# A change to a kernel

A Trainium2 kernel in raw Bass. Each change is traced through the code before it is run; then its result is given, and at the end why.

## The inputs

From the reference program:

~~~python
kernel_name = 'mk_seq_preln_d2_jaxref_r8_2a11ef'
~~~

The reference program's inputs, by name, type and shape:

~~~text
L0_attn_x: float32 [1, 1024, 256]
L0_attn_Wq: float32 [256, 256]
L0_attn_bq: float32 [256]
L0_attn_Wk: float32 [256, 256]
L0_attn_bk: float32 [256]
L0_attn_Wv: float32 [256, 256]
L0_attn_bv: float32 [256]
L0_attn_Wo: float32 [256, 256]
L0_attn_bo: float32 [256]
L0_ffn_wq_gate: int32 [704, 256]
L0_ffn_s_gate: float32 [704]
L0_ffn_wq_up: int32 [704, 256]
L0_ffn_s_up: float32 [704]
L0_ffn_wq_down: int32 [256, 704]
L0_ffn_s_down: float32 [256]
L1_attn_Wq: float32 [256, 256]
L1_attn_Wk: float32 [256, 256]
L1_attn_Wv: float32 [256, 256]
L1_attn_Wo: float32 [256, 256]
L1_ffn_gate_w: float32 [256, 768]
L1_ffn_up_w: float32 [256, 768]
L1_ffn_down_w: float32 [768, 256]
L1_ffn_gate_scale: float32 [768]
L1_ffn_up_scale: float32 [768]
L1_ffn_down_scale: float32 [256]
~~~

## The kernel

This version passes the check below. Parts that the changes do not touch are left out, as marked.

~~~python
from contextlib import ExitStack
import numpy as np
import concourse.bass as bass
from concourse import mybir
P = 128
T, C = 1024, 256
NH, HD = 16, 16
HID0, HID1 = 704, 768
NT = T // P
CH = 512
NC = T // CH
CJ = C // P
G = 4
NG = NH // G
TPC = CH // P
LAYERS = 2
HT = 6
NEG = -3.0e38
EPS = 1e-5
ZERO_POINT = 128.0
SCALE = float(HD) ** -0.5
F32, BF16, FP16, I32 = mybir.dt.float32, mybir.dt.bfloat16, mybir.dt.float16, mybir.dt.int32
ALU = mybir.AluOpType
ACT = mybir.ActivationFunctionType
AX_X = mybir.AxisListType.X
Q_PARTS = (0, 0, 0, 1, 1, 2)
K_PARTS = (2, 0, 1, 0, 1, 0)
QK_ROWS = len(Q_PARTS) * HD
ALIBI_ROWS = (3, 0)
MAX_ROWS = 2
K_MAX = [QK_ROWS + a for a in ALIBI_ROWS]
K_EXP = [k + MAX_ROWS for k in K_MAX]
def qk_job(n):
    return n // (2 * NC), n // 2 % NC, n % 2
N_QK = CJ * NC * 2
def hid_rows(layer, ht):
    return min(P, (HID0, HID1)[layer] - ht * P)
def ring_a_jobs():
    jobs = []
    for L in range(LAYERS):
        jobs += [("xnT", L, t) for t in range(NT)]
        jobs += [("v", L, t) for t in range(NT)]
        if L == 0:
            jobs += [("w1T", m) for m in range(4)]
            jobs += [(w, k) for w in ("gateT", "upT", "downT") for k in range(HT // 2)]
        jobs += [("onT", L, t) for t in range(NT)]
        if L == 0:
            jobs += [("ffnT", L, t) for t in range(NT)]
        jobs += [("gate", L, c, ht) for c in range(NC) for ht in range(HT)]
    return jobs
def ring_b_jobs():
    jobs = []
    for L in range(LAYERS):
        jobs += [("qk", L, n) for n in range(N_QK)]
        if L == 0:
            jobs.append(("bias",))
        for t in range(NT + 2):
            if t < NT:
                jobs.append(("on", L, t))
            if t >= 2:
                jobs.append(("wo", L, t - 2))
        if L == 1:
            jobs += [("ffnT", L, t) for t in range(NT)]
        jobs += [("up", L, c, ht) for c in range(NC) for ht in range(HT)]
        jobs += [("down", L, t) for t in range(NT)]
    return jobs
A_AT = {job: n for n, job in enumerate(ring_a_jobs())}
B_AT = {job: n for n, job in enumerate(ring_b_jobs())}
def max_items(c):
    items = []
    if c > 0:
        items += [(qt, 0, (h,), 0, CH * c) for qt in range(TPC) for h in range(G)]
    for qt in reversed(range(TPC)):
        keys = P * (qt + 1)
        per = CH // keys
        items += [(qt, 1, tuple(range(h, h + per)), CH * c, keys) for h in range(0, G, per)]
    return items
M_BANKS = 3
T_LAG = 2
LEAD = 42
TURN_AHEAD = 5
V_FIRST = 5
PV_LAG = 1
RATIO = 4.4
def attention_order():
    entries = []
    waiting = []
    for cg in range(NC * NG):
        for n, it in enumerate(max_items(cg % NC)):
            entries.append(("max", cg, it))
            if waiting and n == T_LAG:
                entries.append(("turn", waiting.pop()))
        waiting.append(cg)
    entries.append(("turn", waiting.pop()))
    order, done = [], 0
    def upto(n):
        nonlocal done
        while done < min(n, len(entries)):
            order.append(entries[done])
            done += 1
# ... lines 101 to 118 left out
def exp_steps():
    return [(cg, kt) for cg in range(NC * NG) for kt in range(TPC * (cg % NC + 1))]
STEPS = exp_steps()
ORDER = attention_order()
N_MAX = sum(e[0] in ("max", "turn") for e in ORDER)
LAST_STEP = {cg: max(s for s, x in enumerate(STEPS) if x[0] == cg) for cg in range(NC * NG)}
def step_span(s):
    cg, kt = STEPS[s]
    g, c = cg // NC, cg % NC
    return g, c, kt, max(kt * P - c * CH, 0), kt * P >= c * CH
# ... lines 129 to 141 left out
def two_layer_kernel(nc, a, out, tail):
    with ExitStack() as ctx:
        def sb(name, shape, dt):
            return ctx.enter_context(nc.sbuf_tensor(name, shape, dt))
        def sem(name):
            return ctx.enter_context(nc.semaphore(name))
        ps = ctx.enter_context(nc.psum_tensor("ps", [P, 8, CH], F32))
        x = sb("x", [P, NT, C], F32)
        xn = sb("xn", [P, NT, C], F32)
        xnT = sb("xnT", [P, CJ, T], F32)
# ... lines 152 to 155 left out
        kS = sb("kS", [P, NH, T], BF16)
# ... lines 157 to 186 left out
        mv = sb("mv", [P, NT, 2], F32)
        ve = sb("ve", [P, NT], F32)
        rstd = sb("rstd", [P, NT], F32)
# ... lines 190 to 197 left out
        qk_dram = nc.dram_tensor("qk_scratch", [LAYERS, 2, C, len(Q_PARTS), T], BF16, kind="Internal").ap()
        m_dram = nc.dram_tensor("m_scratch", [LAYERS, NC * NG, MAX_ROWS * G * TPC, P], BF16, kind="Internal").ap()
# ... lines 200 to 207 left out
        a_full, a_free = sem("a_full"), sem("a_free")
        b_full, b_free = sem("b_full"), sem("b_free")
# ... lines 210 to 213 left out
        stats_done, rstd_done, xn_done = sem("stats_done"), sem("rstd_done"), sem("xn_done")
        rstd_step = sem("rstd_step")
# ... lines 216 to 222 left out
        ones_k = sem("ones_k")
        ffn0_w, ffn0_d = sem("ffn0_w"), sem("ffn0_d")
        w8_exp, w8_round, w8_step = sem("w8_exp"), sem("w8_round"), sem("w8_step")
# ... lines 226 to 233 left out
        N_STEP = len(STEPS)
        def attn_w(L, m):
            return w0[:, m] if L == 0 else w1T[:, m]
        @block.sync
        def _(sp):
# ... lines 239 to 246 left out
            for m, n in enumerate(("gate", "up")):
                s = a[f"L0_ffn_s_{n}"]
                sp.dma_start(s0[:, m, 0:full], s[0:full * P].rearrange("(k p) -> p k", p=P)).then_inc(ffn0_in, 16)
                sp.dma_start(s0[0:HID0 - full * P, m, full:full + 1], s[full * P:HID0].unsqueeze(1)).then_inc(ffn0_in, 16)
                w = a[f"L0_ffn_wq_{n}"]
                sp.dma_start(g0[:, m, 0:full].bitcast(I32), w[0:full * P].rearrange("(k p) i -> p k i", p=P)).then_inc(ffn0_in, 16)
                sp.dma_start(g0[0:HID0 - full * P, m, full].bitcast(I32), w[full * P:HID0]).then_inc(ffn0_in, 16)
            sp.dma_start(sd0[:], a["L0_ffn_s_down"].rearrange("(j p) -> p j", p=P)).then_inc(ffn0_in, 16)
            sp.dma_start(d0[:, :, :].bitcast(I32), a["L0_ffn_wq_down"].rearrange("(j p) i -> p j i", p=P)).then_inc(ffn0_in, 16)
            sp.dma_start(kS[QK_ROWS:K_EXP[0], :, :], tail).then_inc(tail_in, 16)
            for m, n in enumerate(("Wq", "Wk", "Wv", "Wo")):
                sp.dma_start(w1r[:, m], a[f"L1_attn_{n}"].rearrange("(j p) i -> p j i", p=P)).then_inc(w1_in, 16)
            def save(L, k):
                mt, c, w = qk_job(k)
                for part, done in enumerate((hi_done, mid_done, lo_done)):
                    rows = [r for r, stands in enumerate((Q_PARTS, K_PARTS)[w]) if stands == part]
                    apart = rows[1] - rows[0] if len(rows) > 1 else 1
                    sp.wait_ge(done, L * N_QK + k + 1)
                    sp.dma_start(qk_dram[L, w, mt * P:(mt + 1) * P, rows[0]:rows[-1] + 1:apart, c * CH:(c + 1) * CH],
                                 parts[:, k % 4, part].unsqueeze(1).to_broadcast([P, len(rows), CH])).then_inc(saved[k % 4], 16)
            def spread(L, k):
                mt, c, w = qk_job(k)
                sp.wait_ge(saved[k % 4], 16 * 3 * (2 * L + k // 4 + 1))
                src = qk_dram[L, w, mt * P:(mt + 1) * P, :, c * CH:(c + 1) * CH]
                sp.dma_start((qS, kS)[w][0:QK_ROWS, mt * NH // CJ:(mt + 1) * NH // CJ, c * CH:(c + 1) * CH],
                             src.rearrange("(h d) r t -> (d r) h t", d=HD)).then_inc(stacked[k], 16)
            def spread_max(L, cg):
                g, c = cg // NC, cg % NC
                n = L * NC * NG + cg
                sp.wait_ge(mT_done, n + 1)
                sp.dma_start(m_dram[L, cg], mT[:, cg % 2, :]).then_inc(m_saved, 16)
                sp.wait_ge(m_saved, 16 * (n + 1))
                dst = qS[K_MAX[L]:K_EXP[L], g * G:(g + 1) * G, c * CH:(c + 1) * CH]
                sp.dma_start(dst, m_dram[L, cg].rearrange("(s h t) q -> s h (t q)", s=MAX_ROWS, h=G)).then_inc(m_stacked[cg % 2], 16)
# ... lines 281 to 302 left out
        def _(pool):
            k = [0]
            def chain(ins):
                ins.then_inc(consts_step, 1)
                k[0] += 1
                pool.wait_ge(consts_step, k[0])
            nc.gpsimd.memset(nhalf[:], -0.5)
            nc.gpsimd.memset(ident[:], 0.0)
# ... lines 311 to 313 left out
            for m in (ident, identb):
                nc.gpsimd.affine_select(out=m[:], in_=m[:], compare_op=ALU.not_equal, fill=1.0, base=0,
                                        pattern=[[-1, P]], channel_multiplier=1)
            nc.gpsimd.affine_select(out=mask_q[:], in_=mask_q[:], compare_op=ALU.is_ge, fill=NEG, base=0,
                                    pattern=[[-1, P]], channel_multiplier=1)
            nc.gpsimd.affine_select(out=mask_k[:], in_=mask_k[:], compare_op=ALU.is_ge, fill=NEG, base=0,
                                    pattern=[[1, P]], channel_multiplier=-1).then_inc(consts, 1)
            def rstd_of(n):
                half = slice(4 * (n % 2), 4 * (n % 2) + 4)
                pool.wait_ge(stats_done, n + 1)
                nc.gpsimd.tensor_scalar(ve[:, half], mv[:, half, 1], EPS, None, ALU.add).then_inc(rstd_step, 1)
                pool.wait_ge(rstd_step, n + 1)
                nc.gpsimd.tensor_tensor(rstd[:, half], ve[:, half], nhalf[:, half], ALU.pow).then_inc(rstd_done, 1)
            rstd_of(0)
            rstd_of(1)
            pool.wait_ge(rstd_done, 2)
            chain(nc.gpsimd.memset(qS[QK_ROWS:QK_ROWS + ALIBI_ROWS[0], :, :], 1.0))
            nc.gpsimd.memset(v1[:, :, :, HD:2 * HD], 1.0).then_inc(consts, 1)
            pool.wait_ge(ffn0_in, 16 * 10)
            for m in range(2):
                for ht in range(HT):
                    r = hid_rows(0, ht)
                    w = g0[0:r, m, ht]
                    if m * HT + ht and (r < P or ht == 0):
                        pool.wait_ge(ffn0_w, m * HT + ht)
                    nc.gpsimd.tensor_scalar(w, w.bitcast(I32), -ZERO_POINT, s0[0:r, m, ht:ht + 1], ALU.add, ALU.mult).then_inc(ffn0_w, 1)
            pool.wait_ge(ffn0_w, 2 * HT)
            for j in range(CJ):
                nc.gpsimd.tensor_scalar(d0[:, j], d0[:, j].bitcast(I32), -ZERO_POINT, sd0[:, j:j + 1], ALU.add, ALU.mult).then_inc(ffn0_w, 1)
            pool.wait_ge(xn_done, NT)
            pool.wait_ge(bo_done, 1)
            for t in range(NT):
                nc.gpsimd.tensor_tensor(x[:, t], x[:, t], bo[:], ALU.add).then_inc(x_biased, 1)
            rstd_of(2)
            rstd_of(3)
            pool.wait_ge(b_full, B_AT["on", 0, 0] + 1)
            pool.wait_ge(rstd_done, 4)
            nc.gpsimd.memset(kS[K_MAX[1]:K_EXP[1], :, :], 1.0).then_inc(ones_k, 1)
            pool.wait_ge(ones_k, 1)
            pool.wait_ge(ffn1s_in, 16 * 3)
            pool.wait_ge(b_full, B_AT["wo", 0, NT - 1] + 1)
            w8_src = [a["L1_ffn_gate_w"].rearrange("(j p) i -> p j i", p=P),
                      a["L1_ffn_up_w"].rearrange("(j p) i -> p j i", p=P),
                      a["L1_ffn_down_w"].rearrange("(k p) i -> p k i", p=P)]
            for n in range(3):
                if n == 2:
                    rstd_of(4)
                    rstd_of(5)
                if n:
                    pool.wait_ge(w8_round, n)
                pool.dma_start(w8.rearrange("p (j i) -> p j i", j=w8_src[n].shape[1]), w8_src[n]).then_inc(w8_in, 16)
                pool.wait_ge(w8_exp, n + 1)
                chain(nc.gpsimd.tensor_scalar(w8m, w8m, 2.0 ** -6, 1.5 * 2.0 ** 20, ALU.max, ALU.mult))
                chain(nc.gpsimd.tensor_tensor(w8, w8, w8m, ALU.add))
                chain(nc.gpsimd.tensor_tensor(w8, w8, w8m, ALU.subtract))
                chain(nc.gpsimd.tensor_scalar(w8m, w8, 0.55 * 2.0 ** 120, 0.0, ALU.mult, ALU.mult))
                if n < 2:
                    dst = gu1[:, n].rearrange("p j i -> p (j i)")
                    nc.gpsimd.tensor_tensor(dst, w8, w8m, ALU.add).then_inc(w8_round, 1)
                else:
                    dst = d1[:, :, :].rearrange("p k i -> p (k i)")
                    chain(nc.gpsimd.tensor_tensor(dst, w8, w8m, ALU.add))
                    for ht in range(HT):
                        ins = nc.gpsimd.tensor_tensor(d1[:, ht], d1[:, ht], sd1[:], ALU.mult)
                    ins.then_inc(w8_round, 1)
            rstd_of(6)
            rstd_of(7)
        @block.tensor
        def _(pe):
            def take_a(job):
                n = A_AT[job]
                if n >= 4:
                    pe.wait_ge(a_free, n - 3)
                return ps[:, n % 4]
            def take_b(job):
                n = B_AT[job]
                if n >= 4:
                    pe.wait_ge(b_free, n - 3)
                return ps[:, 4 + n % 4]
            def projection_v(L, t):
                bank = take_a(("v", L, t))
                for j in range(CJ):
                    mmi = nc.tensor.matmul(bank[:, 0:C], xnT[:, j, t * P:(t + 1) * P], attn_w(L, 2)[:, j, :],
                                           start=j == 0, stop=j == CJ - 1)
                mmi.then_inc(a_full, 1)
            def ln_transposes(job, ln, L, take, full):
                for t in range(NT):
                    bank = take((job, L, t))
                    pe.wait_ge(xn_done, ln * NT + t + 1)
                    for j in range(CJ):
                        mmi = nc.tensor.transpose(bank[:, j * P:(j + 1) * P], xn[:, t, j * P:(j + 1) * P], ident[:])
                    mmi.then_inc(full, 1)
            def turn_w1(m):
                bank = take_a(("w1T", m))
                if m == 0:
                    pe.wait_ge(w1_in, 16 * 4)
                for jo in range(CJ):
                    for ji in range(CJ):
                        mmi = nc.tensor.transpose(bank[:, ji * C + jo * P:ji * C + (jo + 1) * P],
                                                  w1r[:, m, jo, ji * P:(ji + 1) * P], ident[:])
                mmi.then_inc(a_full, 1)
            def turn_gate_up(m, k):
                bank = take_a((("gateT", "upT")[m], k))
                pe.wait_ge(ffn0_w, m * HT + 2 * k + 2)
                for i in range(2):
                    r = hid_rows(0, 2 * k + i)
                    for j in range(CJ):
                        mmi = nc.tensor.transpose(bank[:, j * C + i * P:j * C + i * P + r],
                                                  g0[0:r, m, 2 * k + i, j * P:(j + 1) * P], ident[0:r, 0:r])
                mmi.then_inc(a_full, 1)
            def turn_down(k):
                bank = take_a(("downT", k))
                pe.wait_ge(ffn0_w, 2 * HT + CJ)
                for i in range(2):
                    r = hid_rows(0, 2 * k + i)
                    for j in range(CJ):
                        mmi = nc.tensor.transpose(bank[0:r, i * C + j * P:i * C + (j + 1) * P],
                                                  d0[:, j, (2 * k + i) * P:(2 * k + i) * P + r], ident[:])
                mmi.then_inc(a_full, 1)
            def side_job(L, n):
                if n < NT:
                    projection_v(L, n)
                elif L == 0 and n < NT + 4:
                    turn_w1(n - NT)
                elif L == 0 and n < NT + 4 + HT:
                    turn_gate_up((n - NT - 4) // (HT // 2), (n - NT - 4) % (HT // 2))
                elif L == 0 and n < NT + 4 + HT + HT // 2:
                    turn_down(n - NT - 4 - HT)
            def max_scores(L, n, cg, item):
                g, c = cg // NC, cg % NC
                qt, part, heads, key0, keys = item
                bank = ps[:, 4 + n % M_BANKS]
                q0 = c * CH + qt * P
                for i, h in enumerate(heads):
                    span = bank[:, i * keys:(i + 1) * keys]
                    mmi = nc.tensor.matmul(span, qS[0:K_MAX[L], g * G + h, q0:q0 + P],
                                           kS[0:K_MAX[L], g * G + h, key0:key0 + keys], start=True, stop=part == 0)
                    if part == 1:
                        mmi = nc.tensor.matmul(span[:, keys - P:keys], identb[:], mask_q[:], start=False, stop=True)
                mmi.then_inc(m_full, 1)
# ... lines 454 to 466 left out
            def times_v(L, s):
                g, c, kt, off, _ = step_span(s)
                cg = STEPS[s][0]
                n = L * N_STEP + s
                pe.wait_ge(s_free, 2 * (n + 1))
                if kt == 0 and L * NC * NG + cg >= 1:
                    pe.wait_ge(o_taken, L * NC * NG + cg)
                bank = ps[:, 7]
                for h in range(G):
                    mmi = nc.tensor.matmul(bank[32 * h:32 * h + 32, off:CH], v1[:, kt, g * G + h, :],
                                           prob[:, n % 3, h, off:CH], start=kt == 0, stop=s == LAST_STEP[cg])
                mmi.then_inc(pv_done, 1)
            def attention(L):
                m_n = L * N_MAX
                pe.wait_ge(b_free, B_AT["on", L, 0])
                side = V_FIRST
                ready = set()
                for n_entry, entry in enumerate(ORDER):
                    if entry[0] == "max":
                        _, cg, item = entry
                        g, c = cg // NC, cg % NC
                        for n in range(N_QK):
                            mt, nc_, _w = qk_job(n)
                            if mt == g * CJ // NG and nc_ <= c and n not in ready:
                                pe.wait_ge(stacked[n], 16 * (L + 1))
                                ready.add(n)
                        if m_n - L * N_MAX >= M_BANKS or L:
                            pe.wait_ge(m_free, m_n - M_BANKS + 1)
                        max_scores(L, m_n, cg, item)
                        m_n += 1
                        if ("exp", 0, 0) in ORDER[n_entry:]:
                            side_job(L, side)
                            side += 1
                    elif entry[0] == "turn":
                        cg = entry[1]
                        pe.wait_ge(m_free, m_n - M_BANKS + 1)
                        pe.wait_ge(mneg_done, L * NC * NG + cg + 1)
                        nc.tensor.transpose(ps[0:2 * G * TPC, 4 + m_n % M_BANKS, 0:P // 2].bitcast(BF16),
                                            mneg[:, cg % 2].rearrange("p s h t -> p (s h t)"), identb[:]).then_inc(m_full, 1)
                        m_n += 1
                    elif entry[0] == "exp":
                        cg, kt = STEPS[entry[1]]
                        if entry[1:] == (0, 0):
                            pe.wait_ge(a_free, A_AT["onT", L, 0])
                        if kt == 0 and entry[2] == 0:
                            pe.wait_ge(m_stacked[cg % 2], 16 * (L * NC * NG // 2 + cg // 2 + 1))
                        exp_scores(L, entry[1], entry[2])
                    else:
                        times_v(L, entry[1])
            def out_projection(L):
                pe.wait_ge(m_free, (L + 1) * N_MAX)
                pe.wait_ge(o_taken, (L + 1) * NC * NG)
                pe.wait_ge(s_free, 2 * (L + 1) * N_STEP)
                for t in range(NT + 2):
                    if t < NT:
                        bank = take_b(("on", L, t))
                        for g in range(NG):
                            mmi = nc.tensor.transpose(bank[:, g * P:(g + 1) * P], oT[:, g, t * P:(t + 1) * P], ident[:])
                        mmi.then_inc(b_full, 1)
                    if 1 <= t <= NT:
                        bank = take_a(("onT", L, t - 1))
                        pe.wait_ge(b_free, B_AT["on", L, t - 1] + 1)
                        for j in range(CJ):
                            mmi = nc.tensor.transpose(bank[:, j * P:(j + 1) * P], xn[:, t - 1, j * P:(j + 1) * P], ident[:])
                        mmi.then_inc(a_full, 1)
                    if t >= 2:
                        bank = take_b(("wo", L, t - 2))
                        pe.wait_ge(a_free, A_AT["onT", L, t - 2] + 1)
                        for j in range(CJ):
                            mmi = nc.tensor.matmul(bank[:, 0:C], onT[:, t % 2, j], attn_w(L, 3)[:, j, :], start=j == 0, stop=j == CJ - 1)
                        mmi.then_inc(b_full, 1)
            def ffn(L):
                for c in range(NC):
                    for ht in range(HT):
                        r = hid_rows(L, ht)
                        for m, (name, take, full) in enumerate((("gate", take_a, a_full), ("up", take_b, b_full))):
                            bank = take((name, L, c, ht))
                            if L == 0 and ht == 0:
                                pe.wait_ge(a_free, A_AT["ffnT", L, (c + 1) * TPC - 1] + 1)
                            if L == 1 and ht == 0:
                                pe.wait_ge(b_free, B_AT["ffnT", L, (c + 1) * TPC - 1] + 1)
                            if L == 0:
                                for j in range(CJ):
                                    mmi = nc.tensor.matmul(bank[0:r, :], gu0T[:, m, j, ht * P:ht * P + r],
                                                           xnT[:, j, c * CH:(c + 1) * CH], start=j == 0, stop=j == CJ - 1)
                            else:
                                for j in range(CJ):
                                    for s in range(2):
                                        mmi = nc.tensor.matmul(bank[:, :], gu1[:, m, j, ht * P:(ht + 1) * P],
                                                               xhl[:, j, s, c * CH:(c + 1) * CH],
                                                               start=j + s == 0, stop=j == CJ - 1 and s == 1)
                            mmi.then_inc(full, 1)
                for t in range(NT):
                    bank = take_b(("down", L, t))
                    pe.wait_ge(f_done, (L * NC + t // TPC + 1) * HT)
                    if L == 1 and t == 0:
                        pe.wait_ge(w8_round, 3)
                    for ht in range(HT):
                        r = hid_rows(L, ht)
                        w = d0T if L == 0 else d1
                        mmi = nc.tensor.matmul(bank[:, 0:C], fT[0:r, ht, t * P:(t + 1) * P], w[0:r, ht, :],
                                               start=ht == 0, stop=ht == HT - 1)
                    mmi.then_inc(b_full, 1)
            pe.wait_ge(consts, 1)
            for L in range(LAYERS):
                ln_transposes("xnT", 2 * L, L, take_a, a_full)
                if L == 0:
                    pe.wait_ge(w0_in, 16 * 2)
                for n in range(N_QK):
                    mt, c, w = qk_job(n)
                    bank = take_b(("qk", L, n))
                    pe.wait_ge(a_free, A_AT["xnT", L, (c + 1) * TPC - 1] + 1)
                    for j in range(CJ):
                        mmi = nc.tensor.matmul(bank[:, :], attn_w(L, w)[:, j, mt * P:(mt + 1) * P],
                                               xnT[:, j, c * CH:(c + 1) * CH], start=j == 0, stop=j == CJ - 1)
                    mmi.then_inc(b_full, 1)
                if L == 0:
                    bank = take_b(("bias",))
                    pe.wait_ge(bvo_in, 16 * 2)
                    pe.wait_ge(wvo_in, 16 * 2)
                    for j in range(CJ):
                        mmi = nc.tensor.matmul(bank[:, 0:C], bv[:, j:j + 1].to_broadcast([P, P]), w0[:, 3, j, :],
                                               start=j == 0, stop=j == CJ - 1)
                    mmi.then_inc(b_full, 1)
                for side in range(V_FIRST):
                    side_job(L, side)
                if L == 0:
                    pe.wait_ge(consts, 2)
                    pe.wait_ge(tail_in, 16)
                else:
                    pe.wait_ge(ones_k, 1)
                attention(L)
                out_projection(L)
                ln_transposes("ffnT", 2 * L + 1, L, take_a if L == 0 else take_b, a_full if L == 0 else b_full)
                if L == 1:
                    pe.wait_ge(w8_round, 2)
                ffn(L)
        @block.scalar
        def _(act):
            for m, n in enumerate(("Wq", "Wk")):
                act.dma_start(w0[:, m], a[f"L0_attn_{n}"].rearrange("(j p) o -> p j o", p=P)).then_inc(w0_in, 16)
            for m, n in enumerate(("bq", "bk")):
                act.dma_start(bqk[:, m], a[f"L0_attn_{n}"].rearrange("(j p) -> p j", p=P)).then_inc(b0_in, 16)
            def bank_a(job):
                n = A_AT[job]
                act.wait_ge(a_full, n + 1)
                return ps[:, n % 4]
            def drain_transposed(job, L):
                for t in range(NT):
                    bank = bank_a((job, L, t))
                    nc.scalar.copy(xnT[:, :, t * P:(t + 1) * P], bank[:, 0:C].rearrange("p (j t) -> p j t", j=CJ)).then_inc(a_free, 1)
            def qk_parts(L):
                for n in range(N_QK + 1):
                    if n < N_QK:
                        mt, _, w = qk_job(n)
                        job = B_AT["qk", L, n]
                        act.wait_ge(b_full, job + 1)
                        if L * N_QK + n >= 4:
                            act.wait_ge(saved[n % 4], 16 * 3 * (2 * L + n // 4))
                        bias = bqk[:, w, mt:mt + 1] if L == 0 else 0.0
                        nc.scalar.activation(parts[:, n % 4, 0], ps[:, 4 + job % 4], ACT.Identity, bias=bias).then_inc(hi_done, 1)
                    if n >= 1:
                        act.wait_ge(b_free, B_AT["qk", L, n - 1] + 1)
                        nc.scalar.copy(parts[:, (n - 1) % 4, 1], rest[:, (n - 1) % 2]).then_inc(mid_done, 1)
            for L in range(LAYERS):
                drain_transposed("xnT", L)
                if L == 0:
                    act.wait_ge(b0_in, 16 * 2)
# ... lines 635 to 640 left out
                if L == 0:
# ... lines 642 to 650 left out
                    for k in range(HT // 2):
                        bank = bank_a(("downT", k))
                        r = hid_rows(0, 2 * k + 1)
                        if r == P:
                            nc.scalar.copy(d0T[:, 2 * k:2 * k + 2].rearrange("p k o -> p (k o)"), bank).then_inc(a_free, 1)
                        else:
                            nc.scalar.copy(d0T[:, 2 * k], bank[:, 0:C])
                            nc.scalar.copy(d0T[0:r, 2 * k + 1], bank[0:r, C:2 * C]).then_inc(a_free, 1)
# ... lines 659 to 664 left out
                        m = 2 * n + pair
                        act.wait_ge(s_full, m + 1)
                        nc.scalar.activation(prob[:, n % 3, 2 * pair:2 * pair + 2, off:CH],
                                             ps[:, 2 * (m % 2):2 * (m % 2) + 2, off:CH], ACT.Exp, scale=SCALE).then_inc(s_free, 1)
                for t in range(NT):
                    bank = bank_a(("onT", L, t))
                    if t >= 2:
                        act.wait_ge(b_full, B_AT["wo", L, t - 2] + 1)
                    nc.scalar.copy(onT[:, t % 2].rearrange("p j q -> p (j q)"), bank[:, 0:C]).then_inc(a_free, 1)
                if L == 0:
                    drain_transposed("ffnT", L)
                else:
                    for t in range(NT):
                        job = B_AT["ffnT", L, t]
                        act.wait_ge(b_full, job + 1)
                        nc.scalar.copy(xhl[:, :, 0, t * P:(t + 1) * P],
                                       ps[:, 4 + job % 4, 0:C].rearrange("p (j t) -> p j t", j=CJ)).then_inc(fx_hi, 1)
                    act.wait_ge(ffn1s_in, 16 * 3)
                for c in range(NC):
                    for ht in range(HT):
                        r = hid_rows(L, ht)
                        n = (L * NC + c) * HT + ht
                        bank = bank_a(("gate", L, c, ht))
                        if n >= 2:
                            act.wait_ge(f_done, n - 1)
                        scale = 1.0 if L == 0 else s1[:, 0, ht:ht + 1]
                        nc.scalar.activation(sg[0:r, n % 2], bank[0:r], ACT.Silu, scale=scale).then_inc(a_free, 1)
        @block.vector
        def _(dve):
            k = [0]
            def chain(ins):
                ins.then_inc(dve_step, 1)
                k[0] += 1
            def settle():
                dve.wait_ge(dve_step, k[0])
            def bank_b(job):
                n = B_AT[job]
                dve.wait_ge(b_full, n + 1)
                return ps[:, 4 + n % 4]
            def ln_stats(t):
                chain(nc.vector.bn_stats(stats[:, t], x[:, t]))
                settle()
                ins = nc.vector.bn_aggr(mv[:, t], stats[:, t])
                if t % 4 == 3:
                    ins.then_inc(stats_done, 1)
            def ln_normalise(ln):
                for half in range(2):
                    dve.wait_ge(rstd_done, 2 * ln + half + 1)
                    dve.wait_ge(stats_done, 2 * ln + half + 1)
                    for t in range(4 * half, 4 * half + 4):
                        nc.vector.tensor_scalar(xn[:, t], x[:, t], mv[:, t, 0:1], rstd[:, t:t + 1],
                                                ALU.subtract, ALU.mult).then_inc(xn_done, 1)
            def round_w8(n):
                dve.wait_ge(w8_in, 16 * (n + 1))
                if n:
                    dve.wait_ge(w8_round, n)
                nc.vector.tensor_scalar(w8m.bitcast(I32), w8.bitcast(I32), 0x7F800000, None, ALU.bitwise_and).then_inc(w8_exp, 1)
            def add_to_x(job, L, t, last=False):
                bank = bank_b((job, L, t))
                ins = nc.vector.tensor_tensor(x[:, t], bank[:, 0:C], x[:, t], ALU.add)
                return ins
            def attention(L):
                m_n = L * N_MAX
                left = {}
                for entry in ORDER:
                    if entry[0] == "max":
                        _, cg, (qt, part, heads, key0, keys) = entry
                        slot = cg % 2
                        dve.wait_ge(m_full, m_n + 1)
                        src = ps[:, 4 + m_n % M_BANKS, 0:len(heads) * keys].rearrange("p (h k) -> p h k", h=len(heads))
                        ins = nc.vector.tensor_reduce(mx[:, slot, qt, heads[0]:heads[-1] + 1, part], src, AX_X, ALU.max)
                        ins.then_inc(m_free, 1)
                        m_n += 1
                        left[cg] = left.get(cg, len(max_items(cg % NC))) - 1
                        if left[cg] == 0:
                            negate_max(L, cg, m_n)
                    elif entry[0] == "turn":
                        n = L * NC * NG + entry[1]
                        dve.wait_ge(m_full, m_n + 1)
                        if n >= 2:
                            dve.wait_ge(m_stacked[n % 2], 16 * (n // 2))
                        nc.vector.tensor_copy(mT[:, entry[1] % 2], ps[0:2 * G * TPC, 4 + m_n % M_BANKS, 0:P // 2].bitcast(BF16)).then_inc(mT_done, 1)
                        dve.wait_ge(mT_done, n + 1)
                        nc.vector.engine_nop().then_inc(m_free, 1)
                        m_n += 1
                    elif entry[0] == "pv" and entry[1] == LAST_STEP[STEPS[entry[1]][0]]:
                        cg = STEPS[entry[1]][0]
                        if L == 1 and cg == 0:
                            dve.wait_ge(w8_round, 3)
                        dve.wait_ge(pv_done, L * N_STEP + entry[1] + 1)
                        g, c = cg // NC, cg % NC
                        nc.vector.tensor_copy(oT[:, g, c * CH:(c + 1) * CH], ps[:, 7]).then_inc(o_taken, 1)
            def negate_max(L, cg, m_n):
                slot = cg % 2
                dve.wait_ge(m_free, m_n)
                both = mx[:, slot].rearrange("p t h s -> p (t h) s")
                if cg % NC:
                    chain(nc.vector.tensor_tensor(mm[:, slot], both[:, :, 0], both[:, :, 1], ALU.max))
                    settle()
                    top = mm[:, slot].rearrange("p (t h) -> p h t", h=G)
                else:
                    top = both[:, :, 1].rearrange("p (t h) -> p h t", h=G)
                chain(nc.vector.tensor_scalar(mneg[:, slot, 0], top, -1.0, None, ALU.mult))
                settle()
                nc.vector.scalar_tensor_tensor(mneg[:, slot, 1], top, -1.0, mneg[:, slot, 0],
                                               ALU.mult, ALU.subtract).then_inc(mneg_done, 1)
            for h in range(2):
                dve.wait_ge(x_in[h], 16)
                for t in range(4 * h, 4 * h + 4):
                    ln_stats(t)
            for L in range(LAYERS):
                ln_normalise(2 * L)
                if L == 0:
                    dve.wait_ge(b0_in, 16 * 2)
                for n in range(N_QK + 1):
                    if n < N_QK:
                        mt, _, w = qk_job(n)
                        bank = bank_b(("qk", L, n))
                        dve.wait_ge(hi_done, L * N_QK + n + 1)
                        if L * N_QK + n >= 2:
                            dve.wait_ge(lo_done, L * N_QK + n - 1)
                        bias = bqk[:, w, mt:mt + 1] if L == 0 else 0.0
                        nc.vector.scalar_tensor_tensor(rest[:, n % 2], bank, bias, parts[:, n % 4, 0],
                                                       ALU.add, ALU.subtract).then_inc(b_free, 1)
                    if n >= 1:
                        m = n - 1
                        dve.wait_ge(mid_done, L * N_QK + m + 1)
                        nc.vector.tensor_tensor(parts[:, m % 4, 2], rest[:, m % 2], parts[:, m % 4, 1], ALU.subtract).then_inc(lo_done, 1)
                if L == 0:
                    bank = bank_b(("bias",))
                    dve.wait_ge(bvo_in, 16 * 2)
                    nc.vector.tensor_tensor(bo[:], bank[:, 0:C], bo[:], ALU.add).then_inc(bo_done, 1)
                    dve.wait_ge(bo_done, 1)
                    nc.vector.engine_nop().then_inc(b_free, 1)
                if L == 1:
                    round_w8(2)
                attention(L)
                if L == 0:
                    dve.wait_ge(x_biased, NT)
                for t in range(NT + 2):
                    if t < NT:
                        bank = bank_b(("on", L, t)).rearrange("p (h d) -> p h d", h=NH)
                        chain(nc.vector.reciprocal(rec[:, t % 2].unsqueeze(2), bank[:, :, HD:HD + 1]))
                        settle()
                        nc.vector.tensor_tensor(xn[:, t].rearrange("p (h d) -> p h d", h=NH), bank[:, :, 0:HD],
                                                rec[:, t % 2].unsqueeze(2).to_broadcast([P, NH, HD]), ALU.mult).then_inc(b_free, 1)
                    if t >= 2:
                        add_to_x("wo", L, t - 2).then_inc(b_free, 1)
                        dve.wait_ge(b_free, B_AT["wo", L, t - 2] + 1)
                        ln_stats(t - 2)
                ln_normalise(2 * L + 1)
                if L == 1:
                    for t in range(NT):
                        bank = bank_b(("ffnT", L, t))[:, 0:C].rearrange("p (j t) -> p j t", j=CJ)
                        dve.wait_ge(fx_hi, t + 1)
                        nc.vector.tensor_tensor(xhl[:, :, 1, t * P:(t + 1) * P], bank, xhl[:, :, 0, t * P:(t + 1) * P],
                                                ALU.subtract).then_inc(b_free, 1)
                for c in range(NC):
                    for ht in range(HT):
                        if L == 0 and ht == 3:
                            round_w8(c)
                        r = hid_rows(L, ht)
                        n = (L * NC + c) * HT + ht
                        bank = bank_b(("up", L, c, ht))
                        dve.wait_ge(a_free, A_AT["gate", L, c, ht] + 1)
                        f = fT[0:r, ht, c * CH:(c + 1) * CH]
                        if L == 0:
                            ins = nc.vector.tensor_tensor(f, bank[0:r], sg[0:r, n % 2], ALU.mult)
                        else:
                            ins = nc.vector.scalar_tensor_tensor(f, bank[0:r], s1[:, 1, ht:ht + 1], sg[:, n % 2], ALU.mult, ALU.mult)
                        ins.then_inc(f_done, 1)
                        dve.wait_ge(f_done, n + 1)
                        nc.vector.engine_nop().then_inc(b_free, 1)
                for t in range(NT):
                    ins = add_to_x("down", L, t)
                    if L == 0:
                        ins.then_inc(b_free, 1)
                        dve.wait_ge(b_free, B_AT["down", L, t] + 1)
                        ln_stats(t)
                    else:
                        ins.then_inc(x_final, 1)
                        if t < NT - 4:
                            dve.wait_ge(x_final, t + 1)
                            nc.vector.engine_nop().then_inc(b_free, 1)
_INS = ["L0_attn_x", "L0_attn_Wq", "L0_attn_bq", "L0_attn_Wk", "L0_attn_bk", "L0_attn_Wv", "L0_attn_bv", "L0_attn_Wo",
        "L0_attn_bo", "L0_ffn_wq_gate", "L0_ffn_s_gate", "L0_ffn_wq_up", "L0_ffn_s_up", "L0_ffn_wq_down",
        "L0_ffn_s_down", "L1_attn_Wq", "L1_attn_Wk", "L1_attn_Wv", "L1_attn_Wo", "L1_ffn_gate_w", "L1_ffn_up_w",
        "L1_ffn_down_w", "L1_ffn_gate_scale", "L1_ffn_up_scale", "L1_ffn_down_scale"]
def kernel(**inputs):
# ... lines 854 to 857 left out
    for name in _INS:
        arr = np.ascontiguousarray(inputs[name])
        arrays[f"in_{name}"] = arr
        aps[name] = nc.dram_tensor(f"in_{name}", arr.shape, mybir.dt.from_np(arr.dtype), kind="ExternalInput").ap()
    arrays["alibi_tail"] = alibi_tail()
    tail = nc.dram_tensor("alibi_tail", arrays["alibi_tail"].shape, BF16, kind="ExternalInput").ap()
    out = nc.dram_tensor("out", (1, T, C), F32, kind="ExternalOutput").ap()
    two_layer_kernel(nc, aps, out, tail)
    r = run_bass_kernel_spmd(nc, [arrays], core_ids=[0])
    return r.results[0]["out"]
~~~

## The check

Each version is built for the chip and then run in the instruction-level simulator with its race detector on. The run must end, and the outputs must be finite and agree with the reference within bounds. A version can fail by a data race, a semaphore race, a deadlock, NaN or inf, wrong values, a read of memory that it has not written, or a refusal by the build. The simulator fills memory that was never written with NaN and refuses most reads of bytes that still belong to an earlier tile.

## Change 1, to the kernel above

~~~diff
--- before.py
+++ after.py
@@ -44,9 +44,9 @@
             jobs += [("w1T", m) for m in range(4)]
             jobs += [(w, k) for w in ("gateT", "upT", "downT") for k in range(HT // 2)]
         jobs += [("onT", L, t) for t in range(NT)]
-        if L == 0:
-            jobs += [("ffnT", L, t) for t in range(NT)]
-        jobs += [("gate", L, c, ht) for c in range(NC) for ht in range(HT)]
+        gates = [("gate", L, c, ht) for c in range(NC) for ht in range(HT)]
+        turns = [("ffnT", L, t) for t in range(NT)] if L == 0 else []
+        jobs += turns[0:TPC] + gates[0:1] + turns[TPC:] + gates[1:]
     return jobs
 def ring_b_jobs():
     jobs = []
@@ -59,9 +59,9 @@
                 jobs.append(("on", L, t))
             if t >= 2:
                 jobs.append(("wo", L, t - 2))
-        if L == 1:
-            jobs += [("ffnT", L, t) for t in range(NT)]
-        jobs += [("up", L, c, ht) for c in range(NC) for ht in range(HT)]
+        ups = [("up", L, c, ht) for c in range(NC) for ht in range(HT)]
+        turns = [("ffnT", L, t) for t in range(NT)] if L == 1 else []
+        jobs += turns[0:TPC] + ups[0:1] + turns[TPC:] + ups[1:]
         jobs += [("down", L, t) for t in range(NT)]
     return jobs
 A_AT = {job: n for n, job in enumerate(ring_a_jobs())}
@@ -79,6 +79,8 @@
 T_LAG = 2
 LEAD = 42
 TURN_AHEAD = 5
+FIRST_HALF_AFTER = 5
+QK_FIRST = 1
 V_FIRST = 5
 PV_LAG = 1
 RATIO = 4.4
@@ -346,10 +348,6 @@
                 nc.gpsimd.tensor_tensor(x[:, t], x[:, t], bo[:], ALU.add).then_inc(x_biased, 1)
             rstd_of(2)
             rstd_of(3)
-            pool.wait_ge(b_full, B_AT["on", 0, 0] + 1)
-            pool.wait_ge(rstd_done, 4)
-            nc.gpsimd.memset(kS[K_MAX[1]:K_EXP[1], :, :], 1.0).then_inc(ones_k, 1)
-            pool.wait_ge(ones_k, 1)
             pool.wait_ge(ffn1s_in, 16 * 3)
             pool.wait_ge(b_full, B_AT["wo", 0, NT - 1] + 1)
             w8_src = [a["L1_ffn_gate_w"].rearrange("(j p) i -> p j i", p=P),
@@ -362,6 +360,10 @@
                 if n:
                     pool.wait_ge(w8_round, n)
                 pool.dma_start(w8.rearrange("p (j i) -> p j i", j=w8_src[n].shape[1]), w8_src[n]).then_inc(w8_in, 16)
+                if n == 0:
+                    pool.wait_ge(rstd_done, 4)
+                    nc.gpsimd.memset(kS[K_MAX[1]:K_EXP[1], :, :], 1.0).then_inc(ones_k, 1)
+                    pool.wait_ge(ones_k, 1)
                 pool.wait_ge(w8_exp, n + 1)
                 chain(nc.gpsimd.tensor_scalar(w8m, w8m, 2.0 ** -6, 1.5 * 2.0 ** 20, ALU.max, ALU.mult))
                 chain(nc.gpsimd.tensor_tensor(w8, w8, w8m, ALU.add))
@@ -396,8 +398,8 @@
                     mmi = nc.tensor.matmul(bank[:, 0:C], xnT[:, j, t * P:(t + 1) * P], attn_w(L, 2)[:, j, :],
                                            start=j == 0, stop=j == CJ - 1)
                 mmi.then_inc(a_full, 1)
-            def ln_transposes(job, ln, L, take, full):
-                for t in range(NT):
+            def ln_transposes(job, ln, half, L, take, full):
+                for t in range(TPC * half, TPC * (half + 1)):
                     bank = take((job, L, t))
                     pe.wait_ge(xn_done, ln * NT + t + 1)
                     for j in range(CJ):
@@ -536,8 +538,14 @@
                             mmi = nc.tensor.matmul(bank[:, 0:C], onT[:, t % 2, j], attn_w(L, 3)[:, j, :], start=j == 0, stop=j == CJ - 1)
                         mmi.then_inc(b_full, 1)
             def ffn(L):
+                ring = (take_a, a_full) if L == 0 else (take_b, b_full)
+                ln_transposes("ffnT", 2 * L + 1, 0, L, *ring)
+                if L == 1:
+                    pe.wait_ge(w8_round, 2)
                 for c in range(NC):
                     for ht in range(HT):
+                        if (c, ht) == (0, 1):
+                            ln_transposes("ffnT", 2 * L + 1, 1, L, *ring)
                         r = hid_rows(L, ht)
                         for m, (name, take, full) in enumerate((("gate", take_a, a_full), ("up", take_b, b_full))):
                             bank = take((name, L, c, ht))
@@ -569,10 +577,12 @@
                     mmi.then_inc(b_full, 1)
             pe.wait_ge(consts, 1)
             for L in range(LAYERS):
-                ln_transposes("xnT", 2 * L, L, take_a, a_full)
+                ln_transposes("xnT", 2 * L, 0, L, take_a, a_full)
                 if L == 0:
                     pe.wait_ge(w0_in, 16 * 2)
                 for n in range(N_QK):
+                    if n == QK_FIRST:
+                        ln_transposes("xnT", 2 * L, 1, L, take_a, a_full)
                     mt, c, w = qk_job(n)
                     bank = take_b(("qk", L, n))
                     pe.wait_ge(a_free, A_AT["xnT", L, (c + 1) * TPC - 1] + 1)
@@ -597,9 +607,6 @@
                     pe.wait_ge(ones_k, 1)
                 attention(L)
                 out_projection(L)
-                ln_transposes("ffnT", 2 * L + 1, L, take_a if L == 0 else take_b, a_full if L == 0 else b_full)
-                if L == 1:
-                    pe.wait_ge(w8_round, 2)
                 ffn(L)
         @block.scalar
         def _(act):
@@ -611,8 +618,8 @@
                 n = A_AT[job]
                 act.wait_ge(a_full, n + 1)
                 return ps[:, n % 4]
-            def drain_transposed(job, L):
-                for t in range(NT):
+            def drain_transposed(job, L, tiles=range(NT)):
+                for t in tiles:
                     bank = bank_a((job, L, t))
                     nc.scalar.copy(xnT[:, :, t * P:(t + 1) * P], bank[:, 0:C].rearrange("p (j t) -> p j t", j=CJ)).then_inc(a_free, 1)
             def qk_parts(L):
@@ -671,17 +678,23 @@
                     if t >= 2:
                         act.wait_ge(b_full, B_AT["wo", L, t - 2] + 1)
                     nc.scalar.copy(onT[:, t % 2].rearrange("p j q -> p (j q)"), bank[:, 0:C]).then_inc(a_free, 1)
-                if L == 0:
-                    drain_transposed("ffnT", L)
-                else:
-                    for t in range(NT):
+                def transposed_half(half):
+                    tiles = range(TPC * half, TPC * (half + 1))
+                    if L == 0:
+                        drain_transposed("ffnT", L, tiles)
+                        return
+                    for t in tiles:
                         job = B_AT["ffnT", L, t]
                         act.wait_ge(b_full, job + 1)
                         nc.scalar.copy(xhl[:, :, 0, t * P:(t + 1) * P],
                                        ps[:, 4 + job % 4, 0:C].rearrange("p (j t) -> p j t", j=CJ)).then_inc(fx_hi, 1)
+                transposed_half(0)
+                if L == 1:
                     act.wait_ge(ffn1s_in, 16 * 3)
                 for c in range(NC):
                     for ht in range(HT):
+                        if (c, ht) == (0, 1):
+                            transposed_half(1)
                         r = hid_rows(L, ht)
                         n = (L * NC + c) * HT + ht
                         bank = bank_a(("gate", L, c, ht))
@@ -707,13 +720,12 @@
                 ins = nc.vector.bn_aggr(mv[:, t], stats[:, t])
                 if t % 4 == 3:
                     ins.then_inc(stats_done, 1)
-            def ln_normalise(ln):
-                for half in range(2):
-                    dve.wait_ge(rstd_done, 2 * ln + half + 1)
-                    dve.wait_ge(stats_done, 2 * ln + half + 1)
-                    for t in range(4 * half, 4 * half + 4):
-                        nc.vector.tensor_scalar(xn[:, t], x[:, t], mv[:, t, 0:1], rstd[:, t:t + 1],
-                                                ALU.subtract, ALU.mult).then_inc(xn_done, 1)
+            def ln_normalise(ln, half):
+                dve.wait_ge(rstd_done, 2 * ln + half + 1)
+                dve.wait_ge(stats_done, 2 * ln + half + 1)
+                for t in range(TPC * half, TPC * (half + 1)):
+                    nc.vector.tensor_scalar(xn[:, t], x[:, t], mv[:, t, 0:1], rstd[:, t:t + 1],
+                                            ALU.subtract, ALU.mult).then_inc(xn_done, 1)
             def round_w8(n):
                 dve.wait_ge(w8_in, 16 * (n + 1))
                 if n:
@@ -773,8 +785,9 @@
                 for t in range(4 * h, 4 * h + 4):
                     ln_stats(t)
             for L in range(LAYERS):
-                ln_normalise(2 * L)
-                if L == 0:
+                if L == 0:
+                    ln_normalise(0, 0)
+                    ln_normalise(0, 1)
                     dve.wait_ge(b0_in, 16 * 2)
                 for n in range(N_QK + 1):
                     if n < N_QK:
@@ -812,17 +825,23 @@
                         add_to_x("wo", L, t - 2).then_inc(b_free, 1)
                         dve.wait_ge(b_free, B_AT["wo", L, t - 2] + 1)
                         ln_stats(t - 2)
-                ln_normalise(2 * L + 1)
-                if L == 1:
-                    for t in range(NT):
+                    if t - 2 == FIRST_HALF_AFTER:
+                        ln_normalise(2 * L + 1, 0)
+                def transposed_half(half):
+                    for t in range(TPC * half, TPC * (half + 1)):
                         bank = bank_b(("ffnT", L, t))[:, 0:C].rearrange("p (j t) -> p j t", j=CJ)
                         dve.wait_ge(fx_hi, t + 1)
                         nc.vector.tensor_tensor(xhl[:, :, 1, t * P:(t + 1) * P], bank, xhl[:, :, 0, t * P:(t + 1) * P],
                                                 ALU.subtract).then_inc(b_free, 1)
+                if L == 1:
+                    transposed_half(0)
+                ln_normalise(2 * L + 1, 1)
                 for c in range(NC):
                     for ht in range(HT):
                         if L == 0 and ht == 3:
                             round_w8(c)
+                        if L == 1 and (c, ht) == (0, 1):
+                            transposed_half(1)
                         r = hid_rows(L, ht)
                         n = (L * NC + c) * HT + ht
                         bank = bank_b(("up", L, c, ht))
@@ -841,6 +860,10 @@
                         ins.then_inc(b_free, 1)
                         dve.wait_ge(b_free, B_AT["down", L, t] + 1)
                         ln_stats(t)
+                        if t == FIRST_HALF_AFTER:
+                            ln_normalise(2, 0)
+                        if t == NT - 1:
+                            ln_normalise(2, 1)
                     else:
                         ins.then_inc(x_final, 1)
                         if t < NT - 4:
~~~

### Trace

1. Hunks in order.
- `ring_a_jobs`: in layer 0 the A ring ends as ffnT 0..3, gate(0,0), ffnT 4..7, gate(0,1) onward.
- `ring_b_jobs`: the same for layer 1's B ring, with up.
- Constants `FIRST_HALF_AFTER = 5`, `QK_FIRST = 1`.
- Pool: the memset of `kS[96:98]` with `ones_k` moves behind the first w8 DMA; its wait on b_full of on(0,0) goes.
- PE: `ln_transposes` takes a half; ffnT moves into `ffn`, second half at (0,1); xnT's second half comes before qk 1.
- ACT: `drain_transposed` takes tiles; `transposed_half` splits ffnT.
- DVE: `ln_normalise` takes a half. LN1/LN3 half 0 runs after wo tile 5, LN2 halves after down tiles 5 and 7, and `transposed_half` splits the xhl low part.

2. Does each engine follow the new ring A order in layer 0? Call ffnT0 index b, so gate(0,0) is b+4, ffnT4 b+5, ffnT7 b+8, gate(0,1) b+9. PE issues half 0, then gate(0,0) and up(0,0), then half 1 at `(c, ht) == (0, 1)` before `take("gate",0,0,1)`. ACT does `transposed_half(0)`, Silu (0,0), `transposed_half(1)`, Silu (0,1). Both match. ffnT7 shares its bank with b+4 and waits for a_free b+5, which Silu (0,0) gives; that Silu has n=0 and no f_done wait. In layer 1 `turns` is empty for A, so the gates stay in order. Closed by `jobs += turns[0:TPC] + gates[0:1] + ...`.

3. Ring B in layer 1: ffnT0..3, up(0,0), ffnT4..7, up(0,1). PE matches. DVE runs `transposed_half(0)`, `ln_normalise(3, 1)`, up(0,0), `transposed_half(1)`, up(0,1): it matches. ffnT7 needs up(0,0) freed. DVE frees that after a_free of gate(0,0), from ACT's Silu with n=12, whose f_done need is 11, met since layer 0 gives 12. ACT reaches it before its own second half. fx_hi counts 1..8 against `t + 1`. No cycle.

4. Is any FFN operand read before its half is there? Gate(0,0) in layer 0 waits a_free at ffnT3; c=0 reads columns 0..511 only. c=1 waits at ffnT7, now index b+8, so the count includes gate(0,0), which ACT frees between. In layer 1 the b_free wait at ffnT3 comes from DVE after `fx_hi`, so it covers both xhl parts. ACT writes columns 512..1023 while PE reads 0..511: disjoint. Old readers of xnT columns 512.. (v, qk) precede on PE the transposes whose a_full ACT awaits, and matmuls complete in program order by the Trainium skill's page TensorE: Matmul & The Clock Gate.

5. Does the early normalisation overwrite xn still being read? At t=7 of the wo loop DVE has seen b_full of wo 5. PE issued wo 5 after a_free of onT 5, so the transposes of xn[0..5] are complete. `ln_normalise(2L+1, 0)` writes xn[0..3]; tiles 6 and 7, perhaps unread, are not touched. Half 1 runs after wo 7, hence after onT 7. Safe.

6. xn at LN2: half 0 runs after down 5. PE's ffnT transposes precede every down matmul, and DVE waited for b_full of down 5, so xn[0..3] is free. Half 1 after `t == NT - 1` writes xn[4..7], also free.

7. Same-engine reads on DVE: the Trainium skill, in VectorE: DVE Perf Modes, warns that a [P,1] statistic can be read stale without a semaphore. `ln_normalise` waits `stats_done >= 2*ln+half+1`. For LN1 half 0 that is 3, given by bn_aggr of tile 3, and tiles 0..2 precede it. x[0..3] were written by `add_to_x`, each followed by a wait on b_free. For LN2 half 1, 6 comes from tile 7 and x[7] is waited by `b_free, B_AT["down", L, t] + 1`. rstd comes through rstd_done.

8. Can rstd_done be reached? LN1 half 0 needs 3: Pool's `rstd_of(2)` needs stats_done 3, given at wo tile 3, and follows bo_done and x_biased, which do not hang on DVE's loop. LN1 half 1 needs 4 from `rstd_of(3)`, stats_done 4 at wo 7. LN2 half 0 needs 5: Pool reaches `rstd_of(4)` at n=2, after w8_exp 2, which DVE gives at c=1, ht=3, before down. Then stats_done 5 is at down 3. LN2 half 1 needs 6: `rstd_of(5)` waits for stats_done 6, given at down 7 just before. LN3 half 0 needs 7: `rstd_of(6)` follows w8_round 3, which DVE already awaited in layer 1's attention.

9. Statistics reuse: Pool's rstd_of(3) reads mv[4..7]; down's bn_aggr rewrites them only after `ln_normalise(1,1)` waited rstd_done 4. rstd_of(4) rewrites rstd[0..3] after stats_done 5, raised by DVE after its LN1 reads. ve[0:4] was read by rstd_of(2), ordered by Pool's kept `rstd_done, 4` wait. rstd_of(5) rewrites ve[4:8] after the same wait.

10. xn_done runs 8, 12, 16, 20, 24, 28, 32 in LN order. PE asks ln*8+t+1. In layer 0 ffnT4 asks 13, from `ln_normalise(1, 1)`, which DVE runs before up(0,0). In layer 1 ffnT4 asks 29, run before up(0,0) too, and `transposed_half(0)` ahead of it needs only 25..28, already given. No cycle.

11. PE's xnT split: qk 0 has c=0 and waits a_free of xnT3. ACT drains 0..3, then waits for xnT4, which PE issues after qk 0; qk 0 in layer 1 needs b_free of down 4, freed by DVE before its LN2 half 0. qk 1 follows half 1; qk 2 has c=1 and waits xnT7. A's order is unchanged. DVE skips layer 1's old call and loses nothing, since LN2 was made in down.

12. The kS memset: layer 0's attention matmuls read rows 96..98 as alibi. Pool now comes after b_full of wo(0,7), later than on(0,0), so those reads are complete. Layer 1's stacks write rows 0..95. The w8 DMA ahead of it was issued, not awaited, and `ones_k` needs neither DVE nor PE beyond that point; PE waits for it before layer 1's attention. The storage declarations are left out, but any layer-0 FFN writer sharing those rows would already have destroyed the former, earlier ones. Closed.

13. w8_round: PE's `w8_round, 2` wait now sits between half 0 and the first gate, before gu1 is read; down keeps 3. DVE's `round_w8(0)` at ht=3 is after the second half was transposed. ACT keeps `ffn1s_in` before the first scaled Silu.

14. Left out in part: SP's tail and `attention_order`; neither is changed by the diff. New names are defined before use, and all operands keep their old engines and shapes.

15. No fault is found. The riskiest new access is `ln_normalise(2L+1, 0)` writing xn[0..3] inside the wo loop, closed by `bank_b(("wo", L, 5))` behind PE's onT transposes; the next is the interleaved ring, closed by matching orders on PE, ACT and DVE. The forecast is that the version passes.

Verdict before the run: it passes the check (chance of passing: 93 in 100).

### Result

The version passed the check.

## Why change 1 passed

A near version failed with a data race:

~~~text
RaceCondition: Serialization hazard (Pool instruction with Q7 core 6 writing SBUF partitions 96-111 then Pool instruction with Q7 core 0 writing SBUF partitions 96-111): the earlier instruction is Pool instruction #46 and engine Pool is only synchronized with Pool instructions through #45 when the current instruction issues; two Q7 cores both reading, or both writing, the same 16 SBUF partitions at the same time can corrupt data and hang the Pool engine (seen on trn2 hardware). Make the Pool engine wait for the earlier instruction's completion before it issues the current one.
Earlier instruction:
[cut]
~~~

From that version to this one:

~~~diff
--- before.py
+++ after.py
@@ -80,5 +80,5 @@
 LEAD = 42
 TURN_AHEAD = 5
-NORMALISE_AFTER = (5, NT - 1)
+FIRST_HALF_AFTER = 5
 QK_FIRST = 1
 V_FIRST = 5
@@ -362,4 +362,5 @@
                 pool.dma_start(w8.rearrange("p (j i) -> p j i", j=w8_src[n].shape[1]), w8_src[n]).then_inc(w8_in, 16)
                 if n == 0:
+                    pool.wait_ge(rstd_done, 4)
                     nc.gpsimd.memset(kS[K_MAX[1]:K_EXP[1], :, :], 1.0).then_inc(ones_k, 1)
                     pool.wait_ge(ones_k, 1)
@@ -825,6 +826,6 @@
                         dve.wait_ge(b_free, B_AT["wo", L, t - 2] + 1)
                         ln_stats(t - 2)
-                    if t - 2 in NORMALISE_AFTER:
-                        ln_normalise(2 * L + 1, NORMALISE_AFTER.index(t - 2))
+                    if t - 2 == FIRST_HALF_AFTER:
+                        ln_normalise(2 * L + 1, 0)
                 def transposed_half(half):
                     for t in range(TPC * half, TPC * (half + 1)):
@@ -835,4 +836,5 @@
                 if L == 1:
                     transposed_half(0)
+                ln_normalise(2 * L + 1, 1)
                 for c in range(NC):
                     for ht in range(HT):
@@ -859,6 +861,8 @@
                         dve.wait_ge(b_free, B_AT["down", L, t] + 1)
                         ln_stats(t)
-                        if t in NORMALISE_AFTER:
-                            ln_normalise(2, NORMALISE_AFTER.index(t))
+                        if t == FIRST_HALF_AFTER:
+                            ln_normalise(2, 0)
+                        if t == NT - 1:
+                            ln_normalise(2, 1)
                     else:
                         ins.then_inc(x_final, 1)
~~~

The place most easily broken is the moved memset `kS[K_MAX[1]:K_EXP[1], :, :]`. It covers rows 96 and 97, so its cores count from start partition 96 and core 0 writes in 96-111. Pool instructions on all 128 partitions from start 0 use core 6 there. The last such compute instruction before the memset is the `ALU.pow` of `rstd_of(3)`, which writes `rstd` and raises `rstd_done` to 4. Pool's wait on b_full of wo(0,7) and the w8 DMA issue do not wait for it.

`pool.wait_ge(rstd_done, 4)` does. The near version lacked that line, and its message names core 6, then core 0, both writing 96-111, with Pool synchronized only through #45. The text of the earlier one, #46, is cut, but the code fits the pow alone: it is the last Pool compute instruction before the memset, and `pool.wait_ge(rstd_step, n + 1)` just ahead of it synchronizes Pool through the instruction before it, #45. Behind the memset, `pool.wait_ge(ones_k, 1)` keeps the next full-height `w8m` instruction off it.

The deciding rule, that two cores must not both write the same 16 partitions at once, comes from the message. The Trainium skill's GPSIMD Engine Reference supports its ground: consecutive Pool instructions are not a barrier between cores. The kernel before the change had the same two waits around the memset. Moving `ln_normalise(…, 1)` orders DVE and does not make Pool wait; that move without the Pool wait is not run.

The trace in hindsight. The forecast was right. The ring, xn and rstd counts of steps 2 to 11 recount correctly and carry most of the pass. The gap is step 12: it ordered the memset against readers of `kS` only and never asked which Q7 cores write 96-111 in the neighbouring Pool instructions. Step 9 met the `rstd_done, 4` wait but used it only for `ve`. Step 15 names the `xn` write and the ring as the riskiest accesses and leaves out the memset, where the near version failed. Step 12's closing remark says that the storage declarations are left out, though that of `kS` is printed as a tensor of its own; only possible views of it lie in left-out lines. The result supports it on this build in the simulator and settles nothing about the chip.

To carry over. When a Pool instruction that starts at a nonzero partition is moved, count its Q7 cores from its own start and check that Pool waits for the completion of the neighbouring Pool instructions that access those 16 partitions through another core, where both read or both write them, both before and after it. A wait on another engine's semaphore, or a DMA issue in between, does not by itself give that.
